# A change to a kernel

A Trainium2 kernel in raw Bass for eight cores. Each change is traced through the code before it is run; then its result is given, and at the end why.

## The inputs

From the reference program:

~~~python
kernel_name = 'mk_seq_postln_d1_jaxref_1024_255f34'
def setup_inputs(seed: int = 0):
    np.random.seed(seed)
    _w = jnp.asarray
    def _L0_attn_setup():
        import jax, jax.numpy as jnp
        import numpy as np
        D_MODEL = 1024
        N_HEADS = 16
        D_HEAD = D_MODEL // N_HEADS
        BLOCK = 128
        B, T = (2, 2048)
        def _flash_attention(Q, K, V, block_size, scale):
            Bb, H, Tt, d = Q.shape
            n_blocks = Tt // block_size
            Kb = K.reshape(Bb, H, n_blocks, block_size, d).transpose(2, 0, 1, 3, 4)
            Vb = V.reshape(Bb, H, n_blocks, block_size, d).transpose(2, 0, 1, 3, 4)
            starts = jnp.arange(n_blocks) * block_size
            q_pos = jnp.arange(Tt)
            def step(carry, xs):
                m, l, acc = carry
                kb, vb, st = xs
                scores = scale * jnp.einsum('bhtd,bhsd->bhts', Q, kb)
                kv_pos = st + jnp.arange(block_size)
                future = kv_pos[None, :] > q_pos[:, None]
                scores = jnp.where(future[None, None], -jnp.inf, scores)
                m_new = jnp.maximum(m, jnp.max(scores, axis=-1, keepdims=True))
                p = jnp.exp(scores - m_new)
                corr = jnp.exp(m - m_new)
                l = corr * l + jnp.sum(p, axis=-1, keepdims=True)
                acc = corr * acc + jnp.einsum('bhts,bhsd->bhtd', p, vb)
                return ((m_new, l, acc), None)
            m0 = jnp.full((Bb, H, Tt, 1), -jnp.inf, dtype=jnp.float32)
            l0 = jnp.zeros((Bb, H, Tt, 1), dtype=jnp.float32)
            a0 = jnp.zeros((Bb, H, Tt, d), dtype=jnp.float32)
            (m, l, acc), _ = jax.lax.scan(step, (m0, l0, a0), (Kb, Vb, starts))
            return acc / jnp.maximum(l, 1e-12)
        key = jax.random.key(seed)
        ks = jax.random.split(key, 5)
        x = jax.random.normal(ks[0], (B, T, D_MODEL), dtype=jnp.float32)
        def init_w(k):
            return jax.random.normal(k, (D_MODEL, D_MODEL), dtype=jnp.float32) / np.sqrt(D_MODEL).astype(np.float32)
        return {'x': x, 'Wq': init_w(ks[1]), 'Wk': init_w(ks[2]), 'Wv': init_w(ks[3]), 'Wo': init_w(ks[4])}
    _L0_attn_in = _L0_attn_setup()
    def _L0_ffn_setup():
        import jax, jax.numpy as jnp
        import numpy as np
        DIM = 1024
        HIDDEN = 3072
        SCALE = 1.0 / 127.0
        def _dequant(w_int, dtype):
            return w_int.astype(dtype) * jnp.asarray(SCALE, dtype)
        key = jax.random.key(seed)
        k_x, k_g, k_u, k_d = jax.random.split(key, 4)
        x = jax.random.normal(k_x, (4, 2048, DIM), dtype=jnp.float32)
        w_gate = jax.random.randint(k_g, (HIDDEN, DIM), -127, 128, dtype=jnp.int32)
        w_up = jax.random.randint(k_u, (HIDDEN, DIM), -127, 128, dtype=jnp.int32)
        w_down = jax.random.randint(k_d, (DIM, HIDDEN), -127, 128, dtype=jnp.int32)
        return {'x': x, 'w_gate': w_gate, 'w_up': w_up, 'w_down': w_down}
    _L0_ffn_in = _L0_ffn_setup()
    _d = {
        "L0_attn_x": _L0_attn_in["x"],
        "L0_attn_Wq": _L0_attn_in["Wq"],
        "L0_attn_Wk": _L0_attn_in["Wk"],
        "L0_attn_Wv": _L0_attn_in["Wv"],
        "L0_attn_Wo": _L0_attn_in["Wo"],
        "L0_ffn_w_gate": _L0_ffn_in["w_gate"],
        "L0_ffn_w_up": _L0_ffn_in["w_up"],
        "L0_ffn_w_down": _L0_ffn_in["w_down"],
    }
    _x0 = _d["L0_attn_x"]
    _d["L0_attn_x"] = jax.random.normal(jax.random.fold_in(jax.random.key(seed), 1), (4, 4096, 1024), dtype=_x0.dtype)
    del _x0
    return _d
~~~

## The kernel

This version passes the check below. Parts that the changes do not touch are left out, as marked.

~~~python
import numpy as np
import ml_dtypes
from contextlib import ExitStack
import concourse.bass as bass
import concourse.mybir as mybir
from concourse.bass_utils import run_bass_kernel_spmd
F32 = mybir.dt.float32
BF16 = mybir.dt.bfloat16
I32 = mybir.dt.int32
AF = mybir.ActivationFunctionType
AX = mybir.AxisListType
ALU = mybir.AluOpType
SBUF_BASE = 16512
FULL_CFG = dict(D=1024, NH=16, DH=64, HID=3072, T=4096, B=4,
                SCALE=0.125, QSCALE=1.0 / 127.0, EPS=1e-5)
def _own_blocks(cfg, parity):
    return [2 * j + parity for j in range(cfg["T"] // 256)]
def _key_blocks(cfg, parity):
    out = []
    for g in range(cfg["T"] // 1024):
        out += [8 * g + 2 * j + parity for j in range(4)]
        out += [8 * g + 2 * j + 1 - parity for j in range(4)]
    return out
def preload_table_set(nc, set_name):
    from concourse.hw_specs import get_activation_tables
    names = list(get_activation_tables(nc.m.arch))
    idx = names.index(set_name)
    return nc.scalar.add_instruction(mybir.InstLoadActFuncSet(
        name=nc.get_next_instruction_name(), act_func_set_id=idx, ins=[], outs=[]))
class Sem:
    def __init__(self, stack, nc, name):
        self.h = stack.enter_context(nc.semaphore(name))
        self.n = 0
    def inc(self, instr, k=1):
        instr.then_inc(self.h, k)
        self.n += k
        return self.n
def wait(engine, sem, value):
    if value > 0:
        engine.wait_ge(sem.h, value)
def bank_steps(g):
    steps = []
    for kb in range(8 * g):
        steps.append(([(kb, 0, 512, 0)], None))
    own, oth = 8 * g, 8 * g + 4
    for base, m in ((own, 0), (oth, 1)):
        steps.append(([(base, 0, 512, 0)], (m, 1)))
    for base, m in ((own, 0), (oth, 1)):
        steps.append(([(base + 1, 128, 384, 0), (base + 3, 384, 128, 384)], (m, 384)))
    steps.append(([(own + 2, 256, 256, 0), (oth + 2, 256, 256, 256)], (2, 256)))
    return steps
def build_program(cfg):
    D, NH, HID, T = cfg["D"], cfg["NH"], cfg["HID"], cfg["T"]
    NCH = D // 128
    NHC = HID // 128
    TOWN = T // 2
    NTS = T // 512
    NBANK = TOWN // 512
    NPASS = NH // 2
    NTT = TOWN // 128
    NWB = 4
    NPT = 8
    NOS = 2
    QS = cfg["QSCALE"]
    VW = 4 * 65
    EPS = float(cfg["EPS"])
    nc = bass.Bass("TRN2", target_bir_lowering=False, num_devices=1)
    pe, dve, act, pool, sp_q = nc.tensor, nc.vector, nc.scalar, nc.gpsimd, nc.sync
    xP = nc.dram_tensor("xP", [NTS, 128, NCH * 512], F32, kind="ExternalInput").ap()
    xtok = nc.dram_tensor("xtok", [TOWN, D], F32, kind="ExternalInput").ap()
    wqP = nc.dram_tensor("wqP", [NPASS, 128, NCH * 128], F32, kind="ExternalInput").ap()
    wkP = nc.dram_tensor("wkP", [NPASS, 128, NCH * 128], F32, kind="ExternalInput").ap()
    wvP = nc.dram_tensor("wvP", [NPASS // 2, 128, NCH * 256], F32, kind="ExternalInput").ap()
    woP = nc.dram_tensor("woP", [128, NCH * D], F32, kind="ExternalInput").ap()
    wguP = nc.dram_tensor("wguP", [NHC, 128, 2 * D], I32, kind="ExternalInput").ap()
    wdP = nc.dram_tensor("wdP", [128, NHC * D], I32, kind="ExternalInput").ap()
    maskd = nc.dram_tensor("maskd", [128, 3 * 512], BF16, kind="ExternalInput").ap()
    identd = nc.dram_tensor("identd", [128, 128], BF16, kind="ExternalInput").ap()
    selfd = nc.dram_tensor("selfd", [128, 4], F32, kind="ExternalInput").ap()
    yout = nc.dram_tensor("yout", [TOWN, D], F32, kind="ExternalOutput").ap()
    linvd = nc.dram_tensor("linvd", [NPASS * NBANK, 1024], F32, kind="Internal").ap()
    wgub = nc.dram_tensor("wgub", [NHC, 128, 2 * D], BF16, kind="Internal").ap()
    wdb = nc.dram_tensor("wdb", [128, NHC * D], BF16, kind="Internal").ap()
    KB = 1024
    st = ExitStack()
    with st:
        def region(offset):
            at = [SBUF_BASE + offset]
            def place(name, shape, dtype):
                size = {F32: 4, BF16: 2}[dtype]
                for n in shape[1:]:
                    size *= n
                t = nc.alloc_sbuf_tensor_at(name, shape, dtype, offset=at[0])
                at[0] += (size + 31) // 32 * 32
                return t
            return place
        A0, B0, C0 = 0, 64 * KB, 112 * KB
        D0 = C0 + 58 * KB
        F0 = D0 + 28 * KB
        at_a = region(A0)
        xb = [at_a(f"xb{i}", [128, NCH * 512], BF16) for i in range(NTS)]
        at_a = region(A0)
        x1 = [at_a(f"x1_{t}", [128, D], F32) for t in range(NTT)]
# ... lines 104 to 131 left out
        at_f = region(F0)
        sq = at_f("sq", [128, 2048], BF16)
        mk = at_f("mk", [128, 3 * 512], BF16)
        ident = at_f("ident", [128, 128], BF16)
# ... lines 136 to 138 left out
        epsc = at_f("epsc", [128, 1], F32)
        cbias = [at_f(f"cbias{i}", [128, 1], F32) for i in range(2)]
        red = at_f("red", [128, 4], F32)
        e8 = at_f("e8", [128, 8], F32)
        kq = at_f("kq", [128, 4], F32)
        lcol = [at_f(f"lcol{i}", [128, 8], F32) for i in range(4)]
        rcol = [at_f(f"rcol{i}", [128, 8], F32) for i in range(4)]
        st6 = [at_f(f"st6_{i}", [128, 12], F32) for i in range(2)]
        mv = [at_f(f"mv{t}", [128, 8], F32) for t in range(NTT)]
        s_pe = Sem(st, nc, "s_pe")
        s_dve = Sem(st, nc, "s_dve")
        s_act = Sem(st, nc, "s_act")
        s_pool = Sem(st, nc, "s_pool")
        s_ini = Sem(st, nc, "s_ini")
        s_xb = [Sem(st, nc, f"s_xb{i}") for i in range(NTS)]
        s_wk = [Sem(st, nc, f"s_wk{i}") for i in range(2)]
        s_wq = [Sem(st, nc, f"s_wq{i}") for i in range(2)]
# ... lines 156 to 177 left out
        def load_wk(p):
            wk_at[p] = s_wk[p % 2].inc(pool.dma_start(wkb[p % 2][:, :], wkP[p]), 16)
        def load_wq(p):
            wq_at[p] = s_wq[p % 2].inc(pool.dma_start(wqb[p % 2][:, :], wqP[p]), 16)
        def load_wv(v):
            wv_at[v] = s_wv[v % 2].inc(pool.dma_start(wvb[v % 2][:, :], wvP[v]), 16)
        def load_x(ts):
            s_xb[ts].inc(pool.dma_start(xb[ts][:, :], xP[ts]), 16)
        load_wk(0)
        load_x(0)
        load_wq(0)
        load_wv(0)
        for ts in range(1, NTS):
            load_x(ts)
        load_wk(1)
        load_wq(1)
        load_wv(1)
        att_ps = ExitStack()
        sps = [att_ps.enter_context(nc.psum_tensor(f"sps{i}", [128, 1024], F32))
               for i in range(2)]
        ops = att_ps.enter_context(nc.psum_tensor("ops", [65, 1024], F32))
        pp = [att_ps.enter_context(nc.psum_tensor(f"pp{i}", [128, 512], F32))
              for i in range(2)]
        PIECE, LAST, WAITS = 1, 2, 3
        pp_free = [0, 0]
        pp_turn = [0]
        opened = [None]
        def next_pp():
            if opened[0] is not None:
                return 1 - opened[0]["bank"]
            pp_turn[0] += 1
            return pp_turn[0] % 2
        k_ready, q_ready, v_ready, c_ready = {}, {}, {}, {}
        v_done = {0: 2 * NTS}
        def k_group(p, ts):
            i = next_pp()
            wait(pe, s_dve, pp_free[i])
            wait(pe, s_wk[p % 2], wk_at[p])
            wait(pe, s_xb[ts], 16)
            for c in range(NCH):
                mm = pe.matmul(pp[i][:, :], wkb[p % 2][:, c * 128:(c + 1) * 128],
                               xb[ts][:, c * 512:(c + 1) * 512],
                               start=(c == 0), stop=(c == NCH - 1))
                if c < NCH - 1:
                    yield 1.0
            s_pe.inc(mm)
            wait(dve, s_pe, s_pe.n)
            s_dve.inc(dve.tensor_copy(kbuf[p % 2][:, ts * 512:(ts + 1) * 512], pp[i][:, :]))
            pp_free[i] = s_dve.n
            k_ready[p] = s_dve.n
            yield 1.0
# ... lines 229 to 246 left out
        def v_group(v, ts, half):
            i = next_pp()
            wait(pe, s_dve, pp_free[i])
            wait(pe, s_wv[v % 2], wv_at[v])
            wait(pe, s_xb[ts], 16)
            for b in range(2):
                t0 = (2 * half + b) * 128
                for c in range(NCH):
                    mm = pe.matmul(pp[i][:, b * 256:(b + 1) * 256],
                                   xb[ts][:, c * 512 + t0:c * 512 + t0 + 128],
                                   wvb[v % 2][:, c * 256:(c + 1) * 256],
                                   start=(c == 0), stop=(c == NCH - 1))
                    if b == 0 or c < NCH - 1:
                        yield 0.52
            s_pe.inc(mm)
            wait(dve, s_pe, s_pe.n)
            kb = ts * 4 + half * 2
            dst = vbuf[v % 2][:, kb * VW:(kb + 2) * VW].rearrange(
                "p (k c) -> p k c", c=65)[:, :, 0:64]
            src = pp[i][:, :].rearrange("p (k c) -> p k c", c=64)
            s_dve.inc(dve.tensor_copy(dst, src))
            pp_free[i] = s_dve.n
            v_ready[v] = s_dve.n
            yield 0.52
        def turn_on(new):
            old = opened[0]
            if new is not None:
                new["bank"] = next_pp()
                for sem, value in new["waits"]:
                    wait(pe, sem, value)
            if old is not None:
                wait(pe, s_pe, old["began"])
            if new is not None:
                wait(pe, s_dve, pp_free[new["bank"]])
            for c in range(NCH):
                for group, r in ((new, slice(0, 64)), (old, slice(64, 128))):
                    if group is None:
                        continue
                    mms = group["mms"]
                    each = len(mms) // NCH
                    for n in range(c * each, (c + 1) * each):
                        cols, lhs, rhs = mms[n]
                        mm = pe.matmul(pp[group["bank"]][:, cols], lhs[r, :], rhs[r, :],
                                       start=(group is new and n == 0),
                                       stop=(group is old and n == len(mms) - 1),
                                       skip_group_check=True)
                    if c == NCH - 1:
                        group["began"] = s_pe.inc(mm)
                if c == NCH - 1 and old is not None:
                    wait(dve, s_pe, old["began"])
                    pp_free[old["bank"]] = old["finish"](pp[old["bank"]])
                if c == NCH - 1:
                    opened[0] = new
                if c % 4 == 3:
                    yield PIECE
        def k_begin(p, ts):
            def finish(bank):
                k_ready[p] = s_dve.inc(dve.tensor_copy(
                    kbuf[p % 2][:, ts * 512:(ts + 1) * 512], bank[:, :]))
                return s_dve.n
            w = wkb[p % 2]
            mms = [(slice(0, 512), w[:, c * 128:(c + 1) * 128],
                    xb[ts][:, c * 512:(c + 1) * 512]) for c in range(NCH)]
            return turn_on(dict(mms=mms, finish=finish,
                                waits=[(s_wk[p % 2], wk_at[p])] if ts == 0 else []))
        def q_begin(p, g):
            def finish(bank):
                q_ready[p] = s_dve.inc(dve.tensor_scalar_mul(
                    qbuf[p % 2][:, g * 512:(g + 1) * 512], bank[:, :], cfg["SCALE"]))
                return s_dve.n
            w = wqb[p % 2]
            mms = [(slice(0, 512), w[:, c * 128:(c + 1) * 128],
                    xb[2 * g][:, c * 512:(c + 1) * 512]) for c in range(NCH)]
            return turn_on(dict(mms=mms, finish=finish,
                                waits=[(s_wq[p % 2], wq_at[p])] if g == 0 else []))
        def v_begin(v, ts, half):
            def finish(bank):
                kb = ts * 4 + half * 2
                dst = vbuf[v % 2][:, kb * VW:(kb + 2) * VW].rearrange(
                    "p (k c) -> p k c", c=65)[:, :, 0:64]
                src = bank[:, :].rearrange("p (k c) -> p k c", c=64)
                v_ready[v] = s_dve.inc(dve.tensor_copy(dst, src))
                v_done[v] = v_done.get(v, 0) + 1
                return s_dve.n
            mms = [(slice(b * 256, b * 256 + 256),
                    xb[ts][:, c * 512 + (2 * half + b) * 128:c * 512 + (2 * half + b) * 128 + 128],
                    wvb[v % 2][:, c * 256:(c + 1) * 256])
                   for b in range(2) for c in range(NCH)]
            return turn_on(dict(mms=mms, finish=finish,
                                waits=[(s_wv[v % 2], wv_at[v])] if half == 0 else []))
        sq_free = [0]
        sq_at = [0, 0]
        nrm_at = [0, 0, 0]
        act_c = [0]
        e8_free = [0]
        def squares(p, part):
            src = (kbuf[p % 2][:, 0:2048], kbuf[p % 2][:, 2048:4096], qbuf[p % 2][:, :])[part]
            wait(dve, s_dve, max(k_ready[p], q_ready.get(p, 0)))
            wait(dve, s_pe, sq_free[0])
            for h in range(2):
                s_dve.inc(dve.tensor_mul(sq[:, h * 1024:(h + 1) * 1024],
                                         src[:, h * 1024:(h + 1) * 1024],
                                         src[:, h * 1024:(h + 1) * 1024]))
            sq_at[0] = s_dve.n
        def norms(p, part):
            i = next_pp()
            wait(pe, s_dve, max(pp_free[i], sq_at[0], preset))
            for j in range(4):
                mm = pe.matmul(pp[i][32 * j:32 * j + 32, :], onesb[:, :],
                               sq[:, j * 512:(j + 1) * 512], start=True, stop=True)
            s_pe.inc(mm)
            sq_free[0] = s_pe.n
            wait(dve, s_pe, s_pe.n)
            s_dve.inc(dve.reduce_max(red[:, part:part + 1], pp[i][:, :], axis=AX.X))
            pp_free[i] = s_dve.n
            nrm_at[part] = s_dve.n
        def spread(p):
            wait(dve, s_ini, s_ini.n)
            wait(dve, s_dve, s_dve.n)
            wait(dve, s_pe, e8_free[0])
            s_dve.inc(dve.tensor_max(red[:, 0:1], red[:, 0:1], red[:, 1:2]))
            wait(dve, s_dve, s_dve.n)
            dve.tensor_scalar_mul(e8[:, 0:4], self4[:, :], red[:, 0:1])
            s_dve.inc(dve.tensor_scalar_mul(e8[:, 4:8], self4[:, :], red[:, 2:3]))
            sq_at[1] = s_dve.n
        def gather_max(p):
            i = next_pp()
            wait(pe, s_dve, max(pp_free[i], sq_at[1]))
            e8_free[0] = s_pe.inc(pe.matmul(pp[i][:, 0:8], onesf[:, :], e8[:, :],
                                            start=True, stop=True))
            wait(dve, s_pe, s_pe.n)
            wait(dve, s_act, act_c[0])
            s_dve.inc(dve.reduce_max(kq[:, 0:2], pp[i][:, 0:8].rearrange(
                "p (a b) -> p a b", a=2), axis=AX.X))
            pp_free[i] = s_dve.n
            sq_at[1] = s_dve.n
        def roots(p):
            wait(act, s_dve, sq_at[1])
            s_act.inc(act.activation(kq[:, 2:4], kq[:, 0:2], AF.Ln))
            wait(act, s_act, s_act.n)
            act_c[0] = s_act.inc(act.activation(kq[:, 0:2], kq[:, 2:4], AF.Exp, scale=0.5))
            wait(dve, s_act, s_act.n)
            c_ready[p] = s_dve.inc(dve.scalar_tensor_tensor(
                cbias[p % 2][:, 0:1], kq[:, 0:1], -1.0, kq[:, 1:2],
                op0=ALU.mult, op1=ALU.mult))
        pending = []
        tick = [0]
        pieces = [(wgub[n], wguP[n]) for n in range(NHC)]
        pieces += [(wdb[:, n * 2 * D:(n + 1) * 2 * D], wdP[:, n * 2 * D:(n + 1) * 2 * D])
                   for n in range(NHC // 2)]
        def convert_piece():
            if pieces:
                to, of = pieces.pop(0)
                wait(pool, s_pe, s_pe.n)
                s_cv.inc(pool.dma_start(to, of), 16)
        def wo_load(n):
            s_wo.inc(pool.dma_start(wob[:, n * D:(n + 1) * D], woP[:, n * D:(n + 1) * D]), 16)
        def x1_load(t, x_done):
            wait(pool, s_pe, x_done)
            s_x1[t // 4].inc(pool.dma_start(x1[t][:, :], xtok[t * 128:(t + 1) * 128, :]), 16)
        def x_done(tiles, every):
            for k, t in enumerate(range(2 * tiles[0], 2 * tiles[-1] + 2)):
                pending.append((tick[0] + 1 + every * k, lambda t=t, n=s_pe.n: x1_load(t, n)))
            pending.sort(key=lambda e: e[0])
        def filler(p):
            n = p + 1
            v = (p + 2) // 2
            groups = []
            if 2 * v < NPASS:
                lo = 0 if p % 2 == 0 else NTS // 2
                groups = [(v, ts, h) for ts in range(lo, lo + NTS // 2) for h in range(2)]
            def some_values(count):
                for _ in range(count):
                    if groups:
                        yield from v_begin(*groups.pop(0))
            yield from k_begin(n, 0)
            if p % 2 == 0 and 0 < p and v < NPASS // 2:
                wait(pool, s_pe, s_pe.n)
                load_wv(v)
            for ts in (1, 2, 3):
                yield from k_begin(n, ts)
            yield from q_begin(n, 0)
            squares(n, 0)
            yield from q_begin(n, 1)
            norms(n, 0)
            yield LAST
            yield from k_begin(n, 4)
            if n == NPASS - 1:
                x_done(range(0, 4), 5)
            for ts in (5, 6, 7):
                yield from k_begin(n, ts)
            yield from q_begin(n, 2)
            squares(n, 1)
            yield from q_begin(n, 3)
            norms(n, 1)
            yield LAST
            if groups:
                yield from some_values(1)
            else:
                yield from turn_on(None)
            squares(n, 2)
            if n == NPASS - 1:
                x_done(range(4, 8), 8)
            if n + 2 < NPASS:
                wait(pool, s_pe, s_pe.n)
                load_wk(n + 2)
                load_wq(n + 2)
            yield from some_values(2)
            norms(n, 2)
            spread(n)
            yield LAST
            yield from some_values(1)
            gather_max(n)
            yield LAST
            yield from some_values(1)
            roots(n)
            yield from some_values(3)
        def fillers():
            for p in range(NPASS - 1):
                yield from filler(p)
            yield from early_tiles()
        for ts in range(NTS):
            for _ in k_group(0, ts):
                pass
            if ts % 2 == 0:
                for _ in q_group(0, ts // 2):
                    pass
            if ts < NTS - 1:
                for h in range(2):
                    for _ in v_group(0, ts, h):
                        pass
            if ts == NTS // 2:
                squares(0, 0)
            if ts == NTS // 2 + 1:
                norms(0, 0)
            if ts == NTS - 2:
                squares(0, 2)
        wait(pool, s_pe, s_pe.n)
        load_wk(2)
        load_wq(2)
        work = fillers()
        def fill(pieces_now):
            for _ in range(pieces_now):
                if next(work, None) != PIECE:
                    return False
            return True
        norms(0, 2)
        squares(0, 1)
        for _ in v_group(0, NTS - 1, 0):
            pass
        norms(0, 1)
        spread(0)
        for _ in v_group(0, NTS - 1, 1):
            pass
        gather_max(0)
        roots(0)
        plan = []
        for p in range(NPASS):
            for g in range(NBANK):
                bs = bank_steps(g)
                for n, (segs, mask) in enumerate(bs):
                    plan.append(dict(p=p, g=g, unit=p * NBANK + g, segs=segs, mask=mask,
                                     first=(n == 0), last=(n == len(bs) - 1),
                                     opens=(g == 0 and n == 0)))
        exp_at = {}
        pt_at = {}
        pv_at = {}
        evac_at = [0]
        wo_ready, scaled = {}, {}
        def scores(j):
            s = plan[j]
            p, g = s["p"], s["g"]
            buf = sps[j % 2]
            kt, qt = kbuf[p % 2], qbuf[p % 2]
            if j >= 2:
                wait(pe, s_act, exp_at[j - 2])
            if s["opens"]:
                wait(pe, s_dve, max(k_ready[p], q_ready[p]))
            for kb, q0, w, so in s["segs"]:
                for h in range(2):
                    r = slice(64 * h, 64 * h + 64)
                    mm = pe.matmul(buf[:, h * 512 + so:h * 512 + so + w],
                                   kt[r, kb * 128:kb * 128 + 128],
                                   qt[r, g * 512 + q0:g * 512 + q0 + w],
                                   start=True, stop=True)
            s_pe.inc(mm)
            wait(act, s_pe, s_pe.n)
            if s["opens"]:
                wait(act, s_dve, c_ready[p])
            exp_at[j] = s_act.inc(act.activation(pt[j % NPT][:, :], buf[:, :], AF.Exp,
                                                 bias=cbias[p % 2][:, 0:1]))
            pt_at[j] = (s_act, s_act.n)
        def masks(j):
            s = plan[j]
            if s["mask"] is None:
                return
            kind, stride = s["mask"]
            wait(dve, s_act, exp_at[j])
            if j == 0:
                wait(dve, s_ini, s_ini.n)
            t = pt[j % NPT][:, :]
            m = mk[:, kind * 512:(kind + 1) * 512]
            if stride == 1:
                tv = t.rearrange("p (h q) -> p h q", h=2)[:, :, 0:128]
                mv_ = m[:, 0:256].rearrange("p (h q) -> p h q", h=2)
            else:
                tv = t.rearrange("p (h b q) -> p h b q", h=2, q=128)[:, :, 0:4:stride // 128, :]
                mv_ = m.rearrange("p (h b q) -> p h b q", h=2, q=128)
            s_dve.inc(dve.tensor_mul(tv, tv, mv_))
            pt_at[j] = (s_dve, s_dve.n)
        def values(j, half_turn, turn_of_heads):
            s = plan[j]
            p = s["p"]
            vt = vbuf[(p // 2) % 2]
            if half_turn == 0:
                wait(pe, pt_at[j][0], pt_at[j][1])
                if s["first"]:
                    wait(pe, s_dve, evac_at[0])
                if s["opens"]:
                    while v_done[p // 2] < 2 * NTS:
                        next(work)
                    wait(pe, s_dve, v_ready[p // 2])
            for kb, q0, w, so in s["segs"]:
                for half in range(2):
                    h = half ^ turn_of_heads
                    r = slice(64 * half, 64 * half + 64)
                    c0 = kb * VW + (2 * (p % 2) + h) * 65
                    mm = pe.matmul(ops[:, h * 512 + q0:h * 512 + q0 + w],
                                   vt[r, c0:c0 + 65],
                                   pt[j % NPT][r, h * 512 + so:h * 512 + so + w],
                                   start=(s["first"] and half_turn == 0),
                                   stop=(s["last"] and half_turn == 1),
                                   skip_group_check=True)
            pv_at[j] = s_pe.inc(mm)
        ostg_free = [0] * NOS
        lb_free = [0]
        def unit_out(u, j):
            o = ostg[u % NOS]
            wait(dve, s_pool, ostg_free[u % NOS])
            wait(dve, s_pe, pv_at[j])
            evac_at[0] = s_dve.inc(dve.tensor_copy(o[:, :], ops[:, :]))
            i = u % 4
            wait(sp_q, s_dve, s_dve.n)
            s_lc[i].inc(sp_q.dma_start(lcol[i][:, :], o[64:65, :]), 16)
# ... lines 591 to 603 left out
        def unit_scale(u):
            k = 0
            p, g = u // NBANK, u % NBANK
            o = ostg[u % NOS]
            wait(pool, s_lb[k], s_lb[k].n)
            for h in range(2):
                s_pool.inc(pool.tensor_mul(
                    ofm[64 * h:64 * h + 64, p * TOWN + g * 512:p * TOWN + g * 512 + 512],
                    o[0:64, h * 512:(h + 1) * 512], lb[k][:, h * 512:(h + 1) * 512]))
            ostg_free[u % NOS] = s_pool.n
            lb_free[k] = s_pool.n
            scaled[u] = s_pool.n
        def unit_ready(u):
            wo_ready[u] = scaled[u]
        def moments(t, h, ready):
            xv = x1[t][:, h * 512:(h + 1) * 512]
            wait(dve, s_dve, ready)
            s_dve.inc(dve.bn_stats(st6[t % 2][:, 6 * h:6 * h + 6], xv))
        def mean_var(t):
            m = mv[t]
            wait(dve, s_dve, s_dve.n)
            s_dve.inc(dve.bn_aggr(m[:, 0:2], st6[t % 2][:, :]))
            wait(dve, s_dve, s_dve.n)
            return s_dve.inc(dve.tensor_scalar_mul(m[:, 4:5], m[:, 0:1], -1.0))
        ybf_free = [0] * 3
        ybf_at, x1T_at, ln_ready = {}, {}, {}
        early_next = [0]
        turned = [0]
        over = [False]
        def rstd_early(t):
            m = mv[t]
            wait(act, s_dve, ln_ready[t])
            s_act.inc(act.activation(m[:, 5:6], m[:, 1:2], AF.Ln, bias=epsc[:, 0:1]))
            wait(act, s_act, s_act.n)
            ln_ready[t] = s_act.inc(act.activation(m[:, 2:3], m[:, 5:6], AF.Exp, scale=-0.5))
        def ybf_early(t):
            m = mv[t]
            wait(dve, s_act, ln_ready[t])
            s_dve.inc(dve.tensor_mul(m[:, 3:4], m[:, 4:5], m[:, 2:3]))
            wait(dve, s_dve, s_dve.n)
            wait(dve, s_pe, ybf_free[t % 3])
            n = s_dve.inc(dve.tensor_scalar(ybf[t % 3][:, :], x1[t][:, :], m[:, 2:3], m[:, 3:4],
                                            ALU.mult, ALU.add))
            ybf_at[t] = (s_dve, n)
        def early_half(t, h):
            g = t // 4
            def finish(bank):
                if h == 0:
                    wait(dve, s_x1[g], 64)
                xv = x1[t][:, h * 512:(h + 1) * 512]
                free = s_dve.inc(dve.tensor_add(xv, bank[:, :], xv))
                moments(t, h, free)
                if h == 1:
                    ln_ready[t] = mean_var(t)
                    pending.append((tick[0] + 3, lambda: rstd_early(t)))
                    pending.append((tick[0] + 5, lambda: ybf_early(t)))
                    pending.sort(key=lambda e: e[0])
                return free
            waits = []
            if t % 4 == 0 and h == 0:
                waits = [(s_pool, max(wo_ready[p * NBANK + g] for p in range(NPASS))),
                         (s_wo, s_wo.n)]
            mms = [(slice(0, 512), ofm[:, kc * TOWN + t * 128:kc * TOWN + t * 128 + 128],
                    wob[:, kc * D + h * 512:kc * D + h * 512 + 512]) for kc in range(NCH)]
            return turn_on(dict(mms=mms, finish=finish, waits=waits))
        def early_turn(t):
            g, k = t // 4, t % 4
# ... lines 671 to 682 left out
            pp_free[i] = n
            yield LAST
        def early_tiles():
            while early_next[0] < 8 and not over[0]:
                t = early_next[0]
                if (NPASS - 1) * NBANK + t // 4 not in wo_ready:
                    yield WAITS
                    continue
                early_next[0] += 1
                yield from early_half(t, 0)
                yield from early_half(t, 1)
                while turned[0] <= t - 2 and not over[0]:
                    if turned[0] in ybf_at:
                        turned[0] += 1
                        yield from early_turn(turned[0] - 1)
                    else:
                        yield WAITS
            yield from turn_on(None)
        def settle(now):
            while pending and pending[0][0] <= now:
                pending.pop(0)[1]()
        def look_ahead(j):
            if j >= NJ:
                return
            while plan[j]["p"] not in c_ready:
                next(work)
            scores(j)
        def finished(j):
            done = plan[j]
            if done["last"]:
                u = done["unit"]
                unit_out(u, j)
                late = (6, 13) if done["g"] == NBANK - 1 else (8, 20)
                pending.append((tick[0] + late[0], lambda u=u: unit_recip(u)))
                pending.append((tick[0] + late[0], lambda u=u: unit_scale(u)))
                pending.append((tick[0] + late[1], lambda u=u: unit_ready(u)))
                pending.sort(key=lambda e: e[0])
            if done["p"] < NPASS - 1 and j % 13 == 12:
                convert_piece()
            n = j - (NJ - 136)
            if 0 <= n < 48 and n % 8 == 2:
                wait(pool, s_pe, s_pe.n)
                wo_load(2 + n // 8)
            if n in (68, 70):
                wait(pool, s_pe, s_pe.n)
                wo_load((n - 68) // 2)
        NJ = len(plan)
        periods = []
        for first in (j for j in range(NJ) if plan[j]["first"]):
            left = len(bank_steps(plan[first]["g"]))
            parts = -(-left // 3)
            j = first
            for n in range(parts):
                size = -(-left // (parts - n))
                periods.append(list(range(j, j + size)))
                j += size
                left -= size
        periods += [[], []]
        scores(0)
        scores(1)
        fill(2)
        begun, fresh = [], []
        for n, now in enumerate(periods):
            heads = n % 2
            tick[0] = now[-1] if now else NJ
            new_bank = bool(fresh) and plan[fresh[0]]["first"] and fresh[0] > 0
            if begun:
                wait(pe, s_pe, pv_at[begun[-1]])
            pieces_now = 2
            if now and plan[now[0]]["p"] == NPASS - 2 and not new_bank and n % 8 != 4:
                pieces_now = 1
            def seconds(steps):
                for j in steps:
                    values(j, 1, heads)
                    finished(j)
            def firsts(steps):
                for j in steps:
                    values(j, 0, heads)
            def following(steps):
                for j in steps:
                    look_ahead(j + 2)
                    masks(j)
            if new_bank:
                seconds(begun)
                following(now[:1])
                settle(tick[0])
                more = fill(1)
                following(now[1:2])
                if more and pieces_now > 1:
                    fill(1)
                firsts(fresh)
                following(now[2:])
            else:
                seconds(begun[:2])
                following(now[:1])
                seconds(begun[2:])
                firsts(fresh[:2])
                following(now[1:-1])
                firsts(fresh[2:])
                settle(tick[0])
                more = fill(1)
                bank_next = bool(now) and plan[now[0]]["first"]
                if not bank_next:
                    following(now[1:][-1:])
                if more and pieces_now > 1:
                    fill(1)
                if bank_next:
                    following(now[1:][-1:])
            begun, fresh = fresh, now
        over[0] = True
        for _ in work:
            pass
        settle(NJ + 5)
# ... lines 796 to 799 left out
        dps = [[st.enter_context(nc.psum_tensor(f"dps{i}_{h}", [128, 512], F32))
                for h in range(2)] for i in range(2)]
        ups = [st.enter_context(nc.psum_tensor(f"ups{i}", [128, 512], F32)) for i in range(2)]
        gps = st.enter_context(nc.psum_tensor("gps", [128, 512], F32))
        tps = st.enter_context(nc.psum_tensor("tps", [128, 1024], BF16))
        dps_free = [[(s_act, att_act)] * 2, [(s_act, att_act)] * 2]
        tps_free = [(s_dve, att_dve)]
        def rstd_shift(t, ready):
            m = mv[t]
            wait(act, s_dve, ready)
            s_act.inc(act.activation(m[:, 5:6], m[:, 1:2], AF.Ln, bias=epsc[:, 0:1]))
            wait(act, s_act, s_act.n)
            s_act.inc(act.activation(m[:, 2:3], m[:, 5:6], AF.Exp, scale=-0.5))
            wait(act, s_act, s_act.n)
            s_act.inc(act.activation(m[:, 3:4], m[:, 4:5], AF.Identity, scale=m[:, 2:3]))
            wait(act, s_act, s_act.n)
        def out_proj(t):
            g, i = t // 4, t % 2
            if t % 4 == 0:
                wait(pe, s_pool, max(wo_ready[p * NBANK + g] for p in range(NPASS)))
                if t == 0:
                    wait(pe, s_wo, s_wo.n)
# ... lines 822 to 837 left out
        def normalised(t):
            rstd_shift(t, ln_ready[t])
            wait(act, s_pe, ybf_free[t % 3])
            n = s_act.inc(act.activation(ybf[t % 3][:, :], x1[t][:, :], AF.Identity,
                                         bias=mv[t][:, 3:4], scale=mv[t][:, 2:3]))
            ybf_at[t] = (s_act, n)
        def turn(t):
# ... lines 845 to 850 left out
            ybf_free[t % 3] = s_pe.inc(mm)
            wait(act, s_pe, s_pe.n)
            dst = x1T[g][:, :].rearrange("p (c q) -> p c q", c=NCH)[:, :, k * 128:(k + 1) * 128]
            src = tps[:, :].rearrange("p (c q) -> p c q", c=NCH)
            x1T_at[g] = (s_act, s_act.inc(act.copy(dst, src)))
            tps_free[0] = (s_act, s_act.n)
        wgu_free = [att_pe] * NWB
        wgu_at = {}
        wgu_next = [0]
        def load_wgu():
            n = wgu_next[0]
            if n >= NBANK * NHC:
                return
            i = n % NWB
            wait(pool, s_pe, wgu_free[i])
            wgu_at[n] = s_wg[i].inc(pool.dma_start(wgu[i][:, :], wgub[n % NHC]), 16)
            wgu_next[0] += 1
        wd_next = [0]
        def load_wd():
            n = wd_next[0]
            if n < 6:
                s_wd[n].inc(pool.dma_start(wd[:, n * 4 * D:(n + 1) * 4 * D],
                                           wdb[:, n * 4 * D:(n + 1) * 4 * D]), 16)
                wd_next[0] += 1
        wait(pool, s_cv, s_cv.n)
        for _ in range(NWB):
            load_wgu()
# ... lines 878 to 888 left out
        wo_done = s_pe.n
        wait(pool, s_pe, wo_done)
        gps_free = [0]
        ups_free = [0, 0]
# ... lines 893 to 895 left out
        def gate_up(g):
            xt = x1T[g]
            wait(pe, x1T_at[g][0], x1T_at[g][1])
            for hc in range(NHC):
# ... lines 900 to 916 left out
                g_done = wgu_free[i] = s_pe.inc(mm)
                wait(act, s_pe, g_done)
                wait(act, s_dve, sgb_free[j])
                gps_free[0] = s_act.inc(act.activation(sgb[j][:, :], gps[:, :], AF.Silu, scale=QS))
                wait(dve, s_pe, max(wgu_free[i], h_free[0]))
# ... lines 922 to 990 left out
def make_core_inputs(cfg, x, wq, wk, wv, wo, wg, wu, wd):
    bf = ml_dtypes.bfloat16
    tril = np.triu(np.ones((128, 128), np.float32))
    D, HID, T = cfg["D"], cfg["HID"], cfg["T"]
    nch, nhc, npass = D // 128, HID // 128, cfg["NH"] // 2
    def rows_by_chunk(w, cols):
        n = w.shape[0] // cols
        return np.ascontiguousarray(
            w.T.reshape(nch, 128, n, cols).transpose(2, 1, 0, 3)).reshape(n, 128, nch * cols)
# ... lines 1000 to 1027 left out
def assemble_output(cfg, results):
    T, D, B = cfg["T"], cfg["D"], cfg["B"]
    out = np.empty((B, T, D), np.float32)
    for c, r in enumerate(results):
        b, H = c // 2, c % 2
        cols = np.concatenate([np.arange(g * 128, (g + 1) * 128) for g in _own_blocks(cfg, H)])
        out[b, cols, :] = np.asarray(r["yout"])
    return out
# ... lines 1036 to 1049 left out
~~~

## The check

Each version is built for the chip and then run in the instruction-level simulator with its race detector on. The run must end, and the outputs must be finite and agree with the reference within bounds. A version can fail by a data race, a semaphore race, a deadlock, NaN or inf, wrong values, a read of memory that it has not written, or a refusal by the build. The simulator fills memory that was never written with NaN and refuses most reads of bytes that still belong to an earlier tile.

## Change 1, to the kernel above

~~~diff
--- before.py
+++ after.py
@@ -202,13 +202,14 @@
         pp_free = [0, 0]
         pp_turn = [0]
         opened = [None]
+        midway = [False]
         def next_pp():
             if opened[0] is not None:
                 return 1 - opened[0]["bank"]
             pp_turn[0] += 1
             return pp_turn[0] % 2
         k_ready, q_ready, v_ready, c_ready = {}, {}, {}, {}
-        v_done = {0: 2 * NTS}
+        v_done, v_seen = {0: 2 * NTS}, {}
         def k_group(p, ts):
             i = next_pp()
             wait(pe, s_dve, pp_free[i])
@@ -298,6 +299,7 @@
                 if c == NCH - 1:
                     opened[0] = new
                 if c % 4 == 3:
+                    midway[0] = (c < NCH - 1)
                     yield PIECE
         def k_begin(p, ts):
             def finish(bank):
@@ -339,21 +341,22 @@
         nrm_at = [0, 0, 0]
         act_c = [0]
         e8_free = [0]
-        def squares(p, part):
+        def squares(p, part, halves=(0, 1)):
             src = (kbuf[p % 2][:, 0:2048], kbuf[p % 2][:, 2048:4096], qbuf[p % 2][:, :])[part]
             wait(dve, s_dve, max(k_ready[p], q_ready.get(p, 0)))
             wait(dve, s_pe, sq_free[0])
-            for h in range(2):
+            for h in halves:
                 s_dve.inc(dve.tensor_mul(sq[:, h * 1024:(h + 1) * 1024],
                                          src[:, h * 1024:(h + 1) * 1024],
                                          src[:, h * 1024:(h + 1) * 1024]))
             sq_at[0] = s_dve.n
-        def norms(p, part):
+        def norms(p, part, slices=(0, 1, 2, 3)):
             i = next_pp()
             wait(pe, s_dve, max(pp_free[i], sq_at[0], preset))
             for j in range(4):
                 mm = pe.matmul(pp[i][32 * j:32 * j + 32, :], onesb[:, :],
-                               sq[:, j * 512:(j + 1) * 512], start=True, stop=True)
+                               sq[:, slices[j] * 512:(slices[j] + 1) * 512],
+                               start=True, stop=True)
             s_pe.inc(mm)
             sq_free[0] = s_pe.n
             wait(dve, s_pe, s_pe.n)
@@ -386,8 +389,9 @@
             wait(act, s_act, s_act.n)
             act_c[0] = s_act.inc(act.activation(kq[:, 0:2], kq[:, 2:4], AF.Exp, scale=0.5))
             wait(dve, s_act, s_act.n)
-            c_ready[p] = s_dve.inc(dve.scalar_tensor_tensor(
-                cbias[p % 2][:, 0:1], kq[:, 0:1], -1.0, kq[:, 1:2],
+            again = p in c_ready
+            c_ready["all" if again else p] = s_dve.inc(dve.scalar_tensor_tensor(
+                cbias[(p + again) % 2][:, 0:1], kq[:, 0:1], -1.0, kq[:, 1:2],
                 op0=ALU.mult, op1=ALU.mult))
         pending = []
         tick = [0]
@@ -408,22 +412,22 @@
             for k, t in enumerate(range(2 * tiles[0], 2 * tiles[-1] + 2)):
                 pending.append((tick[0] + 1 + every * k, lambda t=t, n=s_pe.n: x1_load(t, n)))
             pending.sort(key=lambda e: e[0])
+        VALUES = [7, 7, 8, 7, 7, 8, 4]
+        v_list = [(v, ts, h) for v in range(1, NPASS // 2) for ts in range(NTS) for h in range(2)]
         def filler(p):
             n = p + 1
-            v = (p + 2) // 2
-            groups = []
-            if 2 * v < NPASS:
-                lo = 0 if p % 2 == 0 else NTS // 2
-                groups = [(v, ts, h) for ts in range(lo, lo + NTS // 2) for h in range(2)]
+            last = n == NPASS - 1
             def some_values(count):
                 for _ in range(count):
-                    if groups:
-                        yield from v_begin(*groups.pop(0))
-            yield from k_begin(n, 0)
-            if p % 2 == 0 and 0 < p and v < NPASS // 2:
-                wait(pool, s_pe, s_pe.n)
-                load_wv(v)
-            for ts in (1, 2, 3):
+                    if v_list and v_left[0] > 0:
+                        v_left[0] -= 1
+                        v, ts, h = v_list.pop(0)
+                        yield from v_begin(v, ts, h)
+                        if (ts, h) == (0, 0) and v == 2:
+                            wait(pool, s_pe, s_pe.n)
+                            load_wv(3)
+            v_left = [VALUES[p]]
+            for ts in (0, 1, 2, 3):
                 yield from k_begin(n, ts)
             yield from q_begin(n, 0)
             squares(n, 0)
@@ -431,27 +435,27 @@
             norms(n, 0)
             yield LAST
             yield from k_begin(n, 4)
-            if n == NPASS - 1:
+            if last:
                 x_done(range(0, 4), 5)
-            for ts in (5, 6, 7):
-                yield from k_begin(n, ts)
+            yield from k_begin(n, 5)
+            if not last:
+                yield from k_begin(n, 6)
+                yield from k_begin(n, 7)
             yield from q_begin(n, 2)
-            squares(n, 1)
+            if last:
+                squares(n, 1, (0,))
+            else:
+                squares(n, 1)
             yield from q_begin(n, 3)
-            norms(n, 1)
+            norms(n, 1, (0, 1, 0, 1) if last else (0, 1, 2, 3))
             yield LAST
-            if groups:
-                yield from some_values(1)
-            else:
-                yield from turn_on(None)
+            yield from some_values(1)
             squares(n, 2)
-            if n == NPASS - 1:
-                x_done(range(4, 8), 8)
             if n + 2 < NPASS:
                 wait(pool, s_pe, s_pe.n)
                 load_wk(n + 2)
                 load_wq(n + 2)
-            yield from some_values(2)
+            yield from some_values(2 if not last else 1)
             norms(n, 2)
             spread(n)
             yield LAST
@@ -460,7 +464,25 @@
             yield LAST
             yield from some_values(1)
             roots(n)
-            yield from some_values(3)
+            yield from some_values(8)
+            if last:
+                yield from k_begin(n, 6)
+                wait(pool, s_pe, s_pe.n)
+                for piece in (6, 7, 1):
+                    wo_load(piece)
+                yield from k_begin(n, 7)
+                yield from turn_on(None)
+                wait(pool, s_pe, s_pe.n)
+                wo_load(0)
+                squares(n, 1, (1,))
+                x_done(range(4, 8), 5)
+                yield LAST
+                norms(n, 1, (2, 3, 2, 3))
+                spread(n)
+                yield LAST
+                gather_max(n)
+                yield LAST
+                roots(n)
         def fillers():
             for p in range(NPASS - 1):
                 yield from filler(p)
@@ -489,7 +511,7 @@
             for _ in range(pieces_now):
                 if next(work, None) != PIECE:
                     return False
-            return True
+            return midway[0]
         norms(0, 2)
         squares(0, 1)
         for _ in v_group(0, NTS - 1, 0):
@@ -498,6 +520,8 @@
         spread(0)
         for _ in v_group(0, NTS - 1, 1):
             pass
+        wait(pool, s_pe, s_pe.n)
+        load_wv(2)
         gather_max(0)
         roots(0)
         plan = []
@@ -507,7 +531,8 @@
                 for n, (segs, mask) in enumerate(bs):
                     plan.append(dict(p=p, g=g, unit=p * NBANK + g, segs=segs, mask=mask,
                                      first=(n == 0), last=(n == len(bs) - 1),
-                                     opens=(g == 0 and n == 0)))
+                                     opens=(g == 0 and n == 0),
+                                     late=(p == NPASS - 1 and g == NBANK - 1)))
         exp_at = {}
         pt_at = {}
         pv_at = {}
@@ -520,7 +545,7 @@
             kt, qt = kbuf[p % 2], qbuf[p % 2]
             if j >= 2:
                 wait(pe, s_act, exp_at[j - 2])
-            if s["opens"]:
+            if s["opens"] or s["late"] and s["first"]:
                 wait(pe, s_dve, max(k_ready[p], q_ready[p]))
             for kb, q0, w, so in s["segs"]:
                 for h in range(2):
@@ -533,8 +558,10 @@
             wait(act, s_pe, s_pe.n)
             if s["opens"]:
                 wait(act, s_dve, c_ready[p])
+            if s["late"] and s["first"]:
+                wait(act, s_dve, c_ready["all"])
             exp_at[j] = s_act.inc(act.activation(pt[j % NPT][:, :], buf[:, :], AF.Exp,
-                                                 bias=cbias[p % 2][:, 0:1]))
+                                                 bias=cbias[(p + s["late"]) % 2][:, 0:1]))
             pt_at[j] = (s_act, s_act.n)
         def masks(j):
             s = plan[j]
@@ -562,10 +589,12 @@
                 wait(pe, pt_at[j][0], pt_at[j][1])
                 if s["first"]:
                     wait(pe, s_dve, evac_at[0])
-                if s["opens"]:
-                    while v_done[p // 2] < 2 * NTS:
+                if s["opens"] or s["mask"]:
+                    while v_done.get(p // 2, 0) < 4 * (s["g"] + 1):
                         next(work)
-                    wait(pe, s_dve, v_ready[p // 2])
+                    if v_seen.get(p // 2, 0) < v_ready[p // 2]:
+                        v_seen[p // 2] = v_ready[p // 2]
+                        wait(pe, s_dve, v_ready[p // 2])
             for kb, q0, w, so in s["segs"]:
                 for half in range(2):
                     h = half ^ turn_of_heads
@@ -706,6 +735,8 @@
                 return
             while plan[j]["p"] not in c_ready:
                 next(work)
+            while plan[j]["late"] and "all" not in c_ready:
+                next(work)
             scores(j)
         def finished(j):
             done = plan[j]
@@ -720,12 +751,9 @@
             if done["p"] < NPASS - 1 and j % 13 == 12:
                 convert_piece()
             n = j - (NJ - 136)
-            if 0 <= n < 48 and n % 8 == 2:
+            if 0 <= n < 32 and n % 8 == 2:
                 wait(pool, s_pe, s_pe.n)
                 wo_load(2 + n // 8)
-            if n in (68, 70):
-                wait(pool, s_pe, s_pe.n)
-                wo_load((n - 68) // 2)
         NJ = len(plan)
         periods = []
         for first in (j for j in range(NJ) if plan[j]["first"]):
@@ -738,6 +766,9 @@
                 j += size
                 left -= size
         periods += [[], []]
+        LIGHT = [(19, 20), (19, 20), (), (19, 20), (19, 20), (),
+                 (0, 2, 5, 6, 7, 9, 10, 11, 12, 13, 16, 17, 18, 19, 20, 21, 22, 23),
+                 (0, 1, 2, 3, 4)]
         scores(0)
         scores(1)
         fill(2)
@@ -749,7 +780,7 @@
             if begun:
                 wait(pe, s_pe, pv_at[begun[-1]])
             pieces_now = 2
-            if now and plan[now[0]]["p"] == NPASS - 2 and not new_bank and n % 8 != 4:
+            if now and n % 24 in LIGHT[plan[now[0]]["p"]]:
                 pieces_now = 1
             def seconds(steps):
                 for j in steps:
~~~

### Trace

1. Hunks in order.
   - `midway` flag and `v_seen` dictionary.
   - `turn_on` sets `midway` at each PIECE.
   - `squares` takes halves of `sq`; `norms` takes slices.
   - `roots` may run twice for one pass. The second run writes `c_ready["all"]` and the other `cbias`.
   - `filler`: value groups come from one `v_list` with quotas `VALUES`, and `load_wv(3)` moves. In the last filler K groups 6 and 7 come late, with `wo_load(6,7,1)` between them, followed by `wo_load(0)`, the second `x_done` and a second norm chain.
   - `fill` returns `midway[0]`; `load_wv(2)` moves to the prologue.
   - `plan` gains `late`; `scores`, `values` and `look_ahead` gain waits and loops.
   - `finished` loses wo pieces 6, 7, 0, 1; `LIGHT` sets the pace.

2. Value quota. `v_list` has 3·8·2 = 48 entries and VALUES sums to 7+7+8+7+7+8+4 = 48. `some_values` offers 1+2+1+1+8 = 13 per filler, and 12 in the last, so every quota is used. Filler 0 takes v=1 groups 0–6, filler 1 takes 7–13, filler 2 takes 14–15 and v=2 0–5, and filler 3 takes v=2 6–12. Filler 4 takes 13–15 and v=3 0–3, filler 5 takes 4–11, and filler 6 takes 12–15.

3. Are values read before they are written? Bank g reads blocks up to 8g+7, and a group writes two blocks, so 4(g+1) groups are needed. Unmasked steps read kb < 8g, covered by the previous bank's masked steps; bank 0 has only masked steps. The loop `while v_done.get(p // 2, 0) < 4 * (s["g"] + 1): next(work)` counts inside `finish`, after the copy is emitted. `v_ready` then exceeds `v_seen` and PE waits on `s_dve`. Pass 2, bank 3 needs 16 groups, and gets 14 and 15 this way at the latest. Pass 0 starts from `v_done` 16, and `v_seen` 0 forces the wait. Closed.

4. Does a value write hit a buffer still in use? v=2 enters `vbuf[0]` late in filler 2, when passes 0 and 1 are over. v=3 enters `vbuf[1]` late in filler 4, after passes 2 and 3. The copy waits for `old["began"]`, a PE count later than those reads, and matmuls complete in program order by the Trainium skill's TensorE page. Writes for later blocks of the current pass touch column ranges disjoint from those being read.

5. Weight loads. `load_wv(2)` overwrites `wvb[0]` after the last `v_group(0, 7, 1)`, with Pool waiting on `s_pe.n`. `load_wv(3)` overwrites `wvb[1]`. It follows the complete `v_begin(2,0,0)`, whose `turn_on` issued the second row half of (1,7,1) and counted it. `s_wv[1]` goes 16 to 32, and every wait for 16 sits on PE before that point. No semaphore ambiguity appears.

6. Pace. Bank steps 5, 13, 21, 29 give 2+5+7+10 = 24 periods. Filler 0 has 19 groups, one of them done by `fill(2)`: 18 + 4 LAST + 1 for the pair 19/20 = 23 periods. Fillers with 7 values take 19+4+1 = 24 and those with 8 take 20+4 = 24. Filler p therefore starts at period 24p−1 with `k_begin(p+1,0)`, which there writes only a `pp` bank. Its copy into `kbuf` comes one period later, when all scores of pass p−1 have been issued and precede the awaited PE count. No overwrite of live keys.

7. Last filler. In pass 6: k1–k3, q0, q1, LAST at 9, k4 at 10–11, k5 at 12–13, q2 at 14, q3 at 15, LAST at 16, values 17–20, LAST at 21, value from 22. Period 23 has two steps, so its first `look_ahead` reaches pass 7 while `c_ready[7]` is missing. The loop pulls the value's second half, `gather_max`, the fourth value, `roots(7)`, and k6's first half. Then masked `values` of pass 6 need `v_done[3]` = 16. One more `next(work)` runs k6's second half, which finishes (3,7,1). All waits name counts already emitted, so no cycle forms.

8. Missing keys. Pass 7 banks 0–2 use blocks below 24, columns 0–3071 of `kbuf[1]`; k6 and k7 write 3072–4095. Bank 3 touches blocks 24–31 only in masked steps, and its first step waits `max(k_ready[p], q_ready[p])`. `look_ahead` forces `"all"` first, emitted after `turn_on(None)` has finished k7. Closed by `while plan[j]["late"] and "all" not in c_ready`.

9. Bound. The first chain squares `halves=(0,)`, columns 2048–3071, after k5's copy, emitted inside q2. Slices 0,1,0,1 avoid the stale half of `sq`. `red[:,0]` becomes the maximum over groups 0–5, enough for banks 0–2. Later `squares(n,1,(1,))` covers 3072–4095, slices 2,3,2,3 rewrite `red[:,1]`, and `spread` folds it into the accumulated `red[:,0]`. `red[:,2]` still holds q. All steps of bank 3 share one bias, so its row sums stay consistent.

10. Does the second `roots` overwrite `cbias[0]` while pass 6 reads it? It runs about pass 7, period 7; every pass 6 exp was emitted before the first pass 7 score. `wait(dve, s_act, s_act.n)` covers those exps. Bank 3's first exp waits `c_ready["all"]`. Banks 0–2 read `cbias[1]`, untouched. `kq` is guarded by `act_c` and `sq_at[1]`, and `e8` by `e8_free`.

11. PSUM. After `turn_on(None)` `opened` is None, so norms and `gather_max` alternate `pp` banks with waits on `pp_free`. None runs between a group's two pieces. The slices of `sq` in `norms` keep their shape, 128 partitions by 512 columns, with legal output starts 0/32/64/96.

12. `wob` pieces. Pieces 2–5 load at n=2,10,18,26, as before. Pieces 6,7,1 load after k6 has turned on, so v=3 and q weights are finished; piece 0 follows `turn_on(None)`. The placement lines are left out. The sizes (4+4+8 KiB of weight buffers against 16 KiB) and the order fit an overlay where 0 is `wkb[1]`, 1 is `wqb[1]` and 6,7 are `wvb[1]`, but the printed lines do not prove it. All eight loads precede `early_tiles`, whose wait uses the full `s_wo.n`.

13. `x1` over `xb`: two 4 KiB tiles per 8 KiB `xb`. The first `x_done` frees `xb[0..3]` after k4, when q1 is complete. Later readers use ts 4–7, and values 12–15 use ts 6 and 7. The second `x_done` follows `turn_on(None)`, when k6, k7 and all values are done. Loads start about step 9 of pass 7 and spread over 36 steps, and `settle(NJ + 5)` flushes any rest. Closed by `n=s_pe.n` captured there.

14. Weighing. No fault appears in the printed lines. The riskiest new access is the second write of `cbias[0]`, closed by the `s_act` wait and the late position. Next is the late K data, closed by bank 3's wait. The unprinted overlay of `wob` is the remaining doubt. The forecast is a pass.

Verdict before the run: it passes the check (chance of passing: 86 in 100).

### Result

The version passed the check. It also gave the right result on a Trainium2 chip.

## Why change 1 passed

A near version read memory that it had not written, or went out of bounds:

~~~text
RuntimeError: Attempt to read data for sbuf tensor wvb1_73 (id: 36) accessed memory that's potentially conflicting with
  - wob_74 (line 93, 
~~~

From that version to this one:

~~~diff
--- before.py
+++ after.py
@@ -468,6 +468,11 @@
             if last:
                 yield from k_begin(n, 6)
+                wait(pool, s_pe, s_pe.n)
+                for piece in (6, 7, 1):
+                    wo_load(piece)
                 yield from k_begin(n, 7)
                 yield from turn_on(None)
+                wait(pool, s_pe, s_pe.n)
+                wo_load(0)
                 squares(n, 1, (1,))
                 x_done(range(4, 8), 5)
@@ -747,10 +752,7 @@
                 convert_piece()
             n = j - (NJ - 136)
-            if 0 <= n < 48 and n % 8 == 2:
+            if 0 <= n < 32 and n % 8 == 2:
                 wait(pool, s_pe, s_pe.n)
                 wo_load(2 + n // 8)
-            if n in (68, 70):
-                wait(pool, s_pe, s_pe.n)
-                wo_load((n - 68) // 2)
         NJ = len(plan)
         periods = []
~~~

The easiest place to break is `wob`, which shares bytes with `wvb[1]`. The last filler now runs four value groups of v=3, all reading `wvb[1]`; before the change `2 * v < NPASS` was 8 < 8 in that filler, so it had none, and the early loads were safe.

The near version kept `0 <= n < 48`, so `finished` issued `wo_load(6)` at n=34 and `wo_load(7)` at n=42. By the period and fill counts these fall in pass 6 at periods 14 and 17, and in period 17 the load is emitted before the `fill` that begins the first value group. `wait(pool, s_pe, s_pe.n)` covers only matmuls already issued, not later readers. The message names a read of `wvb1` conflicting with `wob`; the pieces must be 6 and 7, since 2 to 5 load at the same steps in both versions and 0 and 1 load in pass 7, after the value groups.

Here the limit is 32, leaving pieces 2 to 5, and 6, 7 and 1 are loaded only after `yield from k_begin(n, 6)`. Its `turn_on` issues the second row half of (3,7,1) and counts it, so the Pool wait that follows covers the last read of `wvb[1]`. Piece 0 waits for `turn_on(None)`, which ends k7's reads of its weights.

The rule comes from the code and the message: a load over shared bytes that waits on the current matmul count must be emitted after their last reader.

The trace in hindsight. The forecast was right. Step 12 decides it, with step 2's quota: it places 6, 7 and 1 after k6 and 0 after `turn_on(None)`. It rested on left-out placement lines; the message confirms only that `wob` shares bytes with `wvb1`. Step 14 ranked `cbias` above this overlay, although the near run failed at the overlay.

Step 10, "about pass 7, period 7": recounting gives period 6, since k7 ends in period 0, `turn_on(None)` takes 1 and 2, and three LAST yields take 3 to 5.

Step 13, "Loads start about step 9": `x_done` runs in period 3 with the tick at step 10 of pass 7, so the first is due at step 11.

Step 6, "Its copy into `kbuf` comes one period later": this fails for filler 6. Period 0 of pass 6 is in `LIGHT` and runs only the first half of k1, so the copy comes in period 1, two periods later. None of these changes the ordering. The passed check leaves no race in the simulator from the overlay that step 12 doubted.

To carry over. When work is moved later in a software schedule, list every load placed by step number that reuses the bytes of its operands. A wait on the current matmul count protects only readers already issued, so such a load must follow the last reader in emission order.
